# A change to a kernel

A Trainium2 kernel in raw Bass for eight cores. Each change is traced through the code before it is run; then its result is given, and at the end why.

## The inputs

The reference program's inputs, by name, type and shape, before any split over the cores:

~~~text
x: float32 [16, 256, 128]
ctx_1024: float32 [16, 64, 128]
mask_BxS2_bf0: bool [16, 64]
mask_BxS2_bk0: bool [16, 64]
g_xattn: float32 [2]
g_ffn: float32 [2]
L0_xattn_Wq: float32 [128, 128]
L0_xattn_bq: float32 [128]
L0_xattn_Wk: float32 [128, 128]
L0_xattn_bk: float32 [128]
L0_xattn_Wv: float32 [128, 128]
L0_xattn_bv: float32 [128]
L0_xattn_Wo: float32 [128, 128]
L0_xattn_bo: float32 [128]
L0_ffn_router_w: float32 [128, 4]
L0_ffn_router_b: float32 [4]
L0_ffn_w1: float32 [4, 128, 512]
L0_ffn_w3: float32 [4, 128, 512]
L0_ffn_w2: float32 [4, 512, 128]
L1_xattn_ln_x_w: float32 [128]
L1_xattn_ln_x_b: float32 [128]
L1_xattn_ln_l_w: float32 [128]
L1_xattn_ln_l_b: float32 [128]
L1_xattn_Wq: float32 [128, 512]
L1_xattn_Wkv: float32 [128, 1024]
L1_xattn_q_scale: float32 [64]
L1_xattn_k_scale: float32 [64]
L1_xattn_Wo: float32 [512, 128]
L1_xattn_ln_o_w: float32 [128]
L1_xattn_ln_o_b: float32 [128]
L1_ffn_Wg: float32 [8, 128]
L1_ffn_routing_bias: float32 [8]
L1_ffn_W1: float32 [8, 341, 128]
L1_ffn_W2: float32 [8, 341, 128]
L1_ffn_W3: float32 [8, 128, 341]
L1_ffn_Ws1: float32 [341, 128]
L1_ffn_Ws2: float32 [341, 128]
L1_ffn_Ws3: float32 [128, 341]
~~~

## The kernel

This version passes the check below. Parts that the changes do not touch are left out, as marked.

~~~python
from contextlib import ExitStack
import concourse.bass as bass
import numpy as np
from concourse import mybir
F32 = mybir.dt.float32
F32R = mybir.dt.float32r
I32 = mybir.dt.int32
U8 = mybir.dt.uint8
ACT = mybir.ActivationFunctionType
ALU = mybir.AluOpType
AX = mybir.AxisListType
P = 128
NCORES = 8
NB, NT, NCTX = 16 // NCORES, 256, 64
TOK, CTX = NB * NT, NB * NCTX
TILES = TOK // P
H0, C0 = 16, 8
H1, C1 = 8, 64
INNER = H1 * C1
KEYS = NT + NCTX
# ... lines 21 to 25 left out
LN_EPS = 1e-5
# ... lines 27 to 34 left out
class Layer:
    def __init__(self, name, experts, hidden, routed, top, g):
# ... lines 37 to 43 left out
        self.units = -(-self.hidden // P)
        self.width = [min(P, self.hidden - u * P) for u in range(self.units)]
        self.pattern, self.patterns = [], []
        for u in range(self.units):
            owners = [self.order[u * P + i][0] for i in range(self.width[u])]
            if self.shared and set(owners) == {0}:
                self.pattern.append(None)
                continue
# ... lines 52 to 55 left out
        self.gated = [u for u in range(self.units) if self.pattern[u] is not None]
    def gated_through(self, u):
        return sum(v <= u for v in self.gated)
    def spreads_at(self, u):
        return [p for p, v in enumerate(self.first_unit) if max(v, GATES_IN + 1) == u]
    @property
    def cols(self):
        return 2 * self.hidden + self.units * P
    def at(self, u):
        return u * 3 * P
    def unit_cols(self, u):
        return 2 * self.width[u] + P
# ... lines 68 to 76 stand in the diff
SEL_COLS = (len(L0.patterns) + len(L1.patterns)) * P
SEL_ROWS = P
WA_COLS = 3 * INNER
def pieces(cols, step):
    return [(at, min(step, cols - at)) for at in range(0, cols, step)]
def by_units(L, n):
    return [(L.at(u), sum(L.unit_cols(v) for v in range(u, min(u + n, L.units)))) for u in range(0, L.units, n)]
W0_UNITS, W1_UNITS = 2, 3
W0_PIECES, WA_PIECES, W1_PIECES = by_units(L0, W0_UNITS), pieces(WA_COLS, WA_COLS // 2), by_units(L1, W1_UNITS)
W0_EARLY, W0_NEXT, W1_IN_L0, W1_IN_START = 11, 4, 5, 5
def constants():
    inv = (1.0 / np.float32(10000.0) ** (np.arange(0, C0, 2, dtype=np.float32) / C0)).astype(np.float32)
    t = np.arange(NT, dtype=np.float32)[:, None] * inv[None, :]
# ... lines 90 to 93 left out
    scale = np.float32(C0 ** -0.5)
    rope = np.concatenate([cos[:, :NCTX], sin[:, :NCTX], cos[:, QPOS:] * scale, sin[:, QPOS:] * scale], 1)
    eye = np.eye(P, dtype=np.float32)
# ... lines 97 to 102 left out
    for L in (L0, L1):
# ... lines 104 to 153 left out
def build(nc, ins, out):
    ctx = ExitStack()
    ds = bass.ds
    with ctx:
        def sb(name, shape, dt=F32, scope=ctx):
            return scope.enter_context(nc.sbuf_tensor(name, shape, dt))
# ... lines 160 to 162 left out
        eye = sb("eye", [P, P])
# ... lines 164 to 170 left out
        stat, mv = sb("stat", [P, TILES, 6]), sb("mv", [P, TILES, 2])
        rs, nmr = sb("rs", [P, 3, TILES]), sb("nmr", [P, TILES])
# ... lines 173 to 175 left out
        g2 = sb("g2", [P, TILES, P], F32R)
# ... lines 177 to 185 left out
        act_t = sb("act_t", [P, 2, TOK], scope=scope_b)
# ... lines 187 to 192 left out
        gT = sb("gT", [P, TOK], F32R, scope=scope_b)
# ... lines 194 to 219 left out
        lat32 = sb("lat32", [P, TOK], scope=scope_c)
        kv_hi, kv_lo = (sb(n, [P, TOK], F32R, scope=scope_c) for n in ("kv_hi", "kv_lo"))
# ... lines 222 to 237 left out
        bank = [ctx.enter_context(nc.psum_tensor(f"bank{i}", [P, 512], F32)) for i in range(8)]
# ... lines 239 to 241 left out
        def col(name):
            k = FIRST["cols"][0] + COLS.index(name)
            return first[:, k:k + 1]
# ... lines 245 to 261 left out
        r_given, r_made = sem("variances_given"), sem("inverse_roots_made")
# ... lines 263 to 272 left out
        c_xn, c_xn1, c_lat, c_t, c_tl, c_hi, c_lo, c_proj, c_qk, c_sq, c_ss, c_v, c_rq, c_kcn, c_kn, c_turned, c_tq, c_tk = (
# ... lines 274 to 276 left out
        c_s, c_sm, c_nb, c_exp, c_rd, c_pn, c_pt, c_p0, c_p1, c_p2, c_pv, c_o, c_y, c_yd = (sem(n) for n in (
            "c_scores", "c_masked", "c_bias", "c_exp", "c_sum_reciprocals", "c_p_normed", "c_p_turned", "c_pT0",
            "c_pT1", "c_pT2", "c_pv", "c_oT", "c_y", "c_y_read"))
        class FfnSems:
            def __init__(self, L):
                self.rows, self.turned, self.x_hi, self.x_lo, self.logits, self.shifted, self.gate_exp, self.gates, \
                    self.gates_turned, self.gT, self.up, self.silu, self.h, self.gated, self.hi, self.lo, self.down, \
                    self.spread, self.y_read, self.y_turned, self.x = (sem(f"{L.name}_{n}") for n in (
                        "rows", "turned", "x_hi", "x_lo", "logits", "shifted", "gate_exp", "gates", "gates_turned",
# ... lines 286 to 305 stand in the diff
        QK_TILES = [w for w in WORK if w[0] == "p" and w[1] != "v"]
        V_TILES = [w for w in WORK if w[0] == "p" and w[1] == "v"]
        TQ, TK = [w for w in WORK if w[0] == "tq"], [w for w in WORK if w[0] in ("tc", "tk")]
        TURNS = [w for w in WORK if w[0] in ("tq", "tc", "tk")]
        PROJECTED = [w for w in WORK if w[0] == "p"]
        KEPT = [w for w in QK_TILES if w not in START[:2]]
        def read_of(w):
            if w[0] == "p":
                return (c_v, V_TILES.index(w) + 1) if w[1] == "v" else (c_sq, QK_TILES.index(w) + 1)
# ... lines 315 to 317 left out
        def bank_of(w):
            return bank[START_BANK[w] if w in START else 5 + REST.index(w) % 2]
        def sum_at(kind, t):
            return 1 + 4 * (t // 2) + 2 * (kind == "k") + t % 2
        SLOTS = NB * 4
        AHEAD = 2
        PT_BANKS = (2, 3, 7)
        N_BANKS, L_BANKS = (7, 3), (1, 3)
        SCORE_BANKS = {(m, t): {(0, 1): (2, 7), (1, 0): (4, 3)}.get((m, t), (0, 1)) for m in range(SLOTS) for t in range(2)}
        MIDDLE_BY_ACT = SLOTS - 2
# ... lines 328 to 331 left out
        def _(sp):
# ... lines 333 to 336 left out
            for n, (at, width) in enumerate(W0_PIECES):
# ... lines 338 to 346 left out
                sp.dma_start(w0_raw[:, at:at + width], ins["w0"][:, at:at + width]).then_inc(w0_loaded[n], 16)
            sp.dma_start(wo1[:, :, :], ins["wo1"]).then_inc(late_loaded, 16)
            for n, (at, width) in enumerate(WA_PIECES):
                sp.dma_start(wa_raw[:, at:at + width], ins["wa"][:, at:at + width]).then_inc(wa_loaded[n], 16)
            for n, (at, width) in enumerate(W1_PIECES):
                sp.dma_start(w1_raw[:, at:at + width], ins["w1"][:, at:at + width]).then_inc(w1_loaded[n], 16)
# ... lines 353 to 358 left out
        def _(pool):
# ... lines 360 to 362 left out
            def inverse_root(to, v, n, own_count, mul=1.0, add=LN_EPS, least=None):
                if least is None:
                    ins_ = pool.tensor_scalar(to, v, mul, add, ALU.mult, ALU.add)
                else:
                    ins_ = pool.tensor_scalar(to, v, least, None, ALU.max)
                ins_.then_inc(pool_own, 1)
                pool.wait_ge(pool_own, own_count)
                return pool.tensor_tensor(to, to, minus_half[:, 0:1].to_broadcast([P, n]), ALU.pow)
            def w1_lo_part(u):
                pool.wait_ge(w1_hi_made, u + 1)
                lo_part(w1_raw, w1_hi, w1_lo, L1.at(u), L1.unit_cols(u)).then_inc(w1_lo_made, 1)
# ... lines 374 to 386 left out
            def w0_lo_part(u):
                pool.wait_ge(w0_hi_made, u + 1)
                lo_part(w0_raw, w0_hi, w0_lo, L0.at(u), L0.unit_cols(u)).then_inc(w0_lo_made, 1)
# ... lines 390 to 394 left out
            pool.wait_ge(r_given, 1)
            inverse_root(rs[:, 1, 1:4], mv[:, 1:4, 1], 3, 2).then_inc(r_made, 1)
# ... lines 397 to 399 left out
            pool.tensor_tensor(barred[:, :], barred[:, :], C("barred"), ALU.add).then_inc(pool_own, 1)
# ... lines 401 to 403 left out
            pool.tensor_copy(eye_r[:, :], eye[:, :]).then_inc(a_eye_r, 1)
# ... lines 405 to 420 left out
            pool.wait_ge(r_given, 2)
            inverse_root(rs[:, 1, :], mv[:, :, 1], TILES, 7).then_inc(r_made, 1)
            pool.wait_ge(S_OF[L0.name].rows, 1)
            for u in range(W0_EARLY, W0_EARLY + W0_NEXT):
                w0_lo_part(u)
            pool.wait_ge(S_OF[L0.name].gates, 1)
            for u in range(W0_EARLY + W0_NEXT, L0.units):
# ... lines 428 to 430 left out
            for u in range(L0.units):
                h_low(L0, u)
                if u >= L0.units - W1_IN_L0:
                    w1_lo_part(u - L0.units + W1_IN_L0)
# ... lines 435 to 449 stand in the diff
                    pool.wait_ge(c_rq, 1)
                w1_lo_part(u)
            for m in range(SLOTS):
                for t in range(2):
                    p_normed(m, t)
                for u in rest[m * len(rest) // SLOTS:(m + 1) * len(rest) // SLOTS]:
                    w1_lo_part(u)
            pool.wait_ge(r_given, 5)
            inverse_root(rs[:, 1, 0:2], c_mv[:, :, 1], 2, 12).then_inc(r_made, 1)
            pool.wait_ge(r_given, 6)
            inverse_root(rs[:, 1, 2:4], mv[:, 2:4, 1], 2, 13).then_inc(r_made, 1)
            for u in range(L1.units):
                h_low(L1, u)
        @block.tensor
        def _(pe):
            def keep_clock_up(n, spare=wo1[:, :, :], to=0, parts=4):
                for _ in range(n):
                    pe.matmul(bank[to][:, 0:parts * P], eye[:, :], spare[:, 0:parts, :].rearrange("p a b -> p (a b)"),
                              start=True, stop=True)
            def pass_a():
# ... lines 470 to 502 left out
                pe.matmul(bank[5][0:1, 128:256], col("bv"), wA[:, 5, :], start=True, stop=True).then_inc(a_bv, 1)
# ... lines 504 to 506 left out
                pe.transpose(bank[6][:, 256:256 + CTX], ctxr[:, :], eye[:, :]).then_inc(c_ct, 1)
# ... lines 508 to 523 left out
                for k, done in ((0, a_pT0), (1, a_pT1)):
                    pe.wait_ge(done, 1)
# ... lines 526 to 541 left out
            def c_context(n):
                to, w0 = ((bank[C_BANKS[0]], INNER), (bank[C_BANKS[1]], 2 * INNER))[n]
                pe.wait_ge(*((S_OF[L0.name].silu, L0.units - 1), (S_OF[L0.name].h, L0.units - 2))[n])
                for q, (xt, wt) in enumerate(((ctx_hi, wa_hi), (ctx_hi, wa_lo), (ctx_lo, wa_hi))):
                    mm = pe.matmul(to[:, :], xt[:, :], wt[:, w0:w0 + INNER], start=(q == 0), stop=(q == 2))
                mm.then_inc(c_kvc, 1)
            def ffn(L, w_hi, w_lo, split_done):
                S, G = S_OF[L.name], L.gates
                def logits():
                    pe.wait_ge(S.x_lo, 1)
                    r0 = 0 if L is L0 else 2 * E0
                    for t in range(TILES):
                        o, part = t * 2 * L.E, slice(t * P, (t + 1) * P)
                        pe.matmul(bank[X_BANK][:, o:o + 2 * L.E], xs_hi[:, part], rw_r[:, r0:r0 + 2 * L.E],
                                  start=True, stop=False, skip_group_check=True)
                        mm = pe.matmul(bank[X_BANK][:, o:o + L.E], xs_lo[:, part], rw_r[:, r0:r0 + L.E],
                                       start=False, stop=True, skip_group_check=True)
# ... lines 559 to 570 stand in the diff
                    for n, ((to, at), q) in enumerate(steps):
                        if u == 0 and n == 4:
                            logits()
                        wt, xt = ((w_hi, xs_hi), (w_lo, xs_hi), (w_hi, xs_lo))[q]
                        mm = pe.matmul(to[0:w, :], wt[:, at:at + w], xt[:, :], start=(q == 0), stop=(q == 2))
                    mm.then_inc(S.up, 1)
# ... lines 577 to 582 stand in the diff
                        mm = pe.matmul(bank[Y_BANK][:, :], wt[0:w, at:at + P], ht[0:w, u % HS_BUFS, :],
                                       start=(u == 0 and q == 0), stop=(u == L.units - 1 and q == 2))
                    mm.then_inc(S.down, 1)
                if L is L0:
                    pe.wait_ge(a_rows, 1)
                pe.wait_ge(S.rows, 1)
                for t in range(TILES):
                    mm = pe.transpose(bank[X_BANK][:, t * P:(t + 1) * P], xn[:, t, :], eye[:, :])
                mm.then_inc(S.turned, 1)
                if L is L0:
                    pe.wait_ge(late_loaded, 16)
                keep_clock_up(1, wo1[:, :, :], A_BANKS[1], 2)
                pe.wait_ge(S.x_hi, 1)
                for u in range(L.units):
                    up(u)
# ... lines 598 to 604 stand in the diff
                            down(v)
                    for p in L.spreads_at(u):
                        pe.wait_ge(S.gT, 1)
                        if L is L0 and p == 0:
                            pe.wait_ge(sel_loaded, 16)
# ... lines 610 to 615 stand in the diff
                for v in range(L.units):
                    if L.down_slot(v) >= L.units:
                        if L is L0 and v >= L.units - 2:
                            c_context(v - L.units + 2)
                        down(v)
                for b in range(NB):
                    pe.wait_ge(S.y_read, b + 1)
                    for t in range(2):
                        a = b * NT + t * P
                        mm = pe.transpose(bank[Y_TURNED[b]][:, t * P:(t + 1) * P], acc[:, a:a + P], eye[:, :])
                    mm.then_inc(S.y_turned, 1)
            def c_work(w):
                to = bank_of(w)
                if w in REST:
                    n = REST.index(w)
                    pe.wait_ge(*(read_of(REST[n - 2]) if n >= 2 else ((c_tk, 3), (c_v, 1))[n]))
                else:
                    free = {("p", "k", 0): (S_OF[L0.name].x, NB), ("p", "v", 0): (c_tq, 1)}
                    if w in free:
                        pe.wait_ge(*free[w])
                if w[0] == "p":
                    _, kind, t = w
                    w0 = {"q": 0, "k": INNER, "v": 2 * INNER}[kind]
                    hi, lo = kv_hi[:, t * P:(t + 1) * P], kv_lo[:, t * P:(t + 1) * P]
                    if w[2] >= 2:
                        pe.wait_ge(c_lo, 2)
                    for q, (xt, wt) in enumerate(((hi, wa_hi), (hi, wa_lo), (lo, wa_hi))):
                        if q == 2 and w in START[:2]:
                            continue
                        mm = pe.matmul(to[:, :], xt, wt[:, w0:w0 + INNER], start=(q == 0), stop=(q == 2))
                    if w not in START[:2]:
                        mm.then_inc(c_proj, 1)
                    return
                _, b, c = w
                if w[0] == "o":
                    pe.wait_ge(c_o, 4 * b + 4)
                    for t in range(2):
                        for g in range(4):
                            mm = pe.matmul(to[:, t * P:(t + 1) * P], ocT[:, b, g, t * P:(t + 1) * P], wo1[:, g, :],
                                           start=(g == 0), stop=(g == 3))
                    mm.then_inc(c_y, 1)
                    return
                if w[0] == "tc":
                    pe.wait_ge(c_kcn, 1)
                    for k in range(4):
                        mm = pe.transpose(to[:, k * P:(k + 1) * P], kc32[:, k * P:(k + 1) * P], eye[:, :])
                else:
                    if w[0] == "tq":
                        pe.wait_ge(c_qk, KEPT.index(("p", "q", 2 * b + 1)) + 1)
                    else:
                        pe.wait_ge(c_kn, 3 if b else 1 + c // 2)
                    from_ = q32 if w[0] == "tq" else k32
                    for k in (0, 1):
                        for t in range(2):
                            mm = pe.transpose(to[:, k * NT + t * P:k * NT + (t + 1) * P],
                                              from_[:, 2 * b + t, (c + k) * P:(c + k + 1) * P], eye[:, :])
                mm.then_inc(c_turned, 1)
            def c_scores(m, t):
                b, g = divmod(m, 4)
                pe.wait_ge(c_tq, TQ.index(("tq", b, g // 2 * 2)) + 1)
                pe.wait_ge(c_tk, TK.index(("tk", b, g // 2 * 2)) + 1)
                if m < AHEAD:
                    if (m, t) == (1, 0):
                        pe.wait_ge(c_lat, 1)
                    if (m, t) == (1, 1):
                        pe.wait_ge(c_sm, 2)
                else:
                    pe.wait_ge(c_sm, 4 * m + 2 * t)
                for half in range(2):
                    part = slice(64 * half, 64 * half + 64)
                    pe.matmul(bank[SCORE_BANKS[m, t][half]][:, 0:KEYS], qcT[part, b, g, t * P:(t + 1) * P], kcT[part, b, g, :],
                              start=True, stop=True).then_inc(c_s, 1)
            def c_turn_p(m, kt):
# ... lines 689 to 695 left out
                at = kt * P if kt < 2 or b == 0 else KEYS - P
                r = P if kt < 2 or b == 1 else NCTX
                for it in range(4):
                    t, half = divmod(it, 2)
                    to = half * NT + t * P
                    mm = pe.transpose(bank[PT_BANKS[kt]][0:r, to:to + P], sc[:, m % 3, it, at:at + r], eye[:, :])
                mm.then_inc(c_pt, 1)
            def c_values(m):
# ... lines 704 to 706 left out
                pe.wait_ge(c_v, V_TILES.index(("p", "v", 2 * b + 1)) + 1)
# ... lines 708 to 718 left out
            def turn_rows(b):
# ... lines 720 to 722 left out
                for to, done in ((N_BANKS[b], c_t), (L_BANKS[b], c_tl)):
                    if done is c_t or to != N_BANKS[b]:
                        for t in range(2):
                            mm = pe.transpose(bank[to][:, t * P:(t + 1) * P], xn[:, 2 * b + t, :], eye[:, :])
                        mm.then_inc(done, 1)
            def pass_c():
                turn_rows(0)
                keep_clock_up(1, parts=2, to=2)
                pe.wait_ge(c_hi, 1)
                for w in START[:2]:
                    c_work(w)
                pe.wait_ge(c_lo, 1)
                for _, _, t in START[:2]:
# ... lines 736 to 738 left out
                for w in START[2:]:
                    c_work(w)
                c_scores(0, 0)
                c_scores(0, 1)
                for w in RAMP:
# ... lines 744 to 767 stand in the diff
            keep_clock_up(4, wA[:, 0:4, :])
            pe.wait_ge(rw_ready, 1)
            pe.wait_ge(c_clo, 1)
            ffn(L0, w0_hi, w0_lo, lambda u: pe.wait_ge(w0_lo_made, u + 1))
            keep_clock_up(4, to=1)
            pass_c()
            keep_clock_up(8)
            ffn(L1, w1_hi, w1_lo, lambda u: pe.wait_ge(w1_lo_made, u + 1))
        @block.scalar
        def _(act):
            def hi_part(raw, hi, at, width):
                return act.copy(hi[:, at:at + width], raw[:, at:at + width])
            def w0_hi_part(u):
                act.wait_ge(w0_loaded[u // W0_UNITS], 16)
                hi_part(w0_raw, w0_hi, L0.at(u), L0.unit_cols(u)).then_inc(w0_hi_made, 1)
            def w1_hi_part(u):
                act.wait_ge(w1_loaded[u // W1_UNITS], 16)
                hi_part(w1_raw, w1_hi, L1.at(u), L1.unit_cols(u)).then_inc(w1_hi_made, 1)
            def pass_a():
# ... lines 787 to 789 left out
                act.dma_start(eye[:, :], ins["eye"]).then_inc(eye_loaded, 16)
# ... lines 791 to 805 left out
                act.activation(omT[:, :], bank[0][:, 0:NB], ACT.Identity, scale=1.0 / NCTX).then_inc(a_mean, 1)
                act.wait_ge(c_ct, 1)
                act.activation(ctx32[:, :], bank[6][:, 256:256 + CTX], ACT.Identity, scale=col("ln_x_w"),
                               bias=col("ln_x_b")).then_inc(c_c32, 1)
                act.wait_ge(a_mean, 2)
                act.copy(om_rows[:, :, :], omT[:, :].unsqueeze(2).to_broadcast([P, NB, P])).then_inc(a_om, 1)
                act.wait_ge(c_c32, 1)
                act.copy(ctx_hi[:, :], ctx32[:, :]).then_inc(c_chi, 1)
                for g in range(4):
                    part = slice(4 * g, 4 * g + 4)
                    act.wait_ge(a_sm, g + 1)
                    act.activation(pr[:, part, :], sm[:, part, :], ACT.Exp).then_inc(a_exp, 1)
# ... lines 818 to 820 left out
                act.copy(pT[:, 0:4, :].rearrange("p a b -> p (a b)"), bank[5][:, :]).then_inc(a_pT0, 1)
                act.copy(oT[:, :, 0:P - NCTX], omT[:, :].unsqueeze(2).to_broadcast([P, NB, P - NCTX])).then_inc(a_ou, 1)
                for u in range(hi_early + 3, L0.units):
                    w0_hi_part(u)
                act.wait_ge(a_nmr, 1)
                for t in (0, 2):
                    ins_ = act.activation(xn[:, t, :], x[:, t, :], ACT.Identity, scale=rs[:, 1, t:t + 1],
                                          bias=nmr[:, t:t + 1])
                ins_.then_inc(a_rows, 1)
            def ffn(L):
                S, E, G = S_OF[L.name], L.E, L.gates
                def silu(u):
                    w = L.width[u]
# ... lines 834 to 840 stand in the diff
                    if L.pattern[u] is not None:
                        act.wait_ge(S.gated, L.gated_through(u))
                    if u >= HS_BUFS:
                        act.wait_ge(S.down, u - HS_BUFS + 1)
                    act.copy(h_hi[0:w, u % HS_BUFS, :], h32[0:w, u % H_BUFS, :]).then_inc(S.hi, 1)
                act.wait_ge(S.turned, 1)
                act.copy(xs_hi[:, :], bank[X_BANK][:, :]).then_inc(S.x_hi, 1)
                if L is L0:
                    for n, piece in enumerate(WA_PIECES):
                        act.wait_ge(wa_loaded[n], 16)
                        hi_part(wa_raw, wa_hi, *piece).then_inc(wa_hi_made, 1)
                act.wait_ge(S.shifted, 1)
                act.activation(gex[:, :, 0:E], lgd[:, :, 0:E], ACT.Exp).then_inc(S.gate_exp, 1)
                for u in range(L.units):
# ... lines 855 to 861 stand in the diff
                    if L is L0:
                        for v in (2 * u - 2, 2 * u - 1):
                            if 0 <= v < L1.units:
                                w1_hi_part(v)
                for v in range(L.units):
                    if L.high_slot(v) >= L.units:
                        h_high(v)
                if L is L0:
                    act.wait_ge(c_kvc, 1)
                    act.activation(sq[:, 1, :], bank[C_BANKS[0]][:, :], ACT.Square).then_inc(c_ctx_read, 1)
                    act.copy(kc32[:, :], bank[C_BANKS[0]][:, :]).then_inc(c_ctx_read, 1)
                    act.activation(warm[:, :], tg[:, 0:1], ACT.Exp)
                act.wait_ge(S.down, L.units)
                for b in range(NB):
                    part = slice(b * NT, (b + 1) * NT)
                    act.copy(acc[:, part], bank[Y_BANK][:, part]).then_inc(S.y_read, 1)
            def c_context_in():
                act.wait_ge(c_kvc, 2)
                act.copy(vc32[:, :], bank[C_BANKS[1]][:, :]).then_inc(c_ctx_read, 1)
# ... lines 881 to 889 stand in the diff
                if n >= 1:
                    act.wait_ge(c_ss, n)
                act.activation(sq[:, n % 2, :], bank_of(w)[:, :], ACT.Square).then_inc(c_sq, 1)
            def c_work(w):
                from_ = bank_of(w)
                if w[0] == "p":
                    _, kind, t = w
                    act.wait_ge(c_proj, PROJECTED.index(w) + 1)
                    if kind == "v":
                        act.copy(v32[:, t, :], from_[:, :]).then_inc(c_v, 1)
                        return
                    act.copy((q32 if kind == "q" else k32)[:, t, :], from_[:, :]).then_inc(c_qk, 1)
                    if w in REST:
                        c_square(w)
                    return
                if w[0] == "o":
                    return
                _, b, c = w
                act.wait_ge(c_turned, TURNS.index(w) + 1)
                if w[0] == "tq":
                    act.copy(qcT[:, b, c:c + 2, :].rearrange("p a b -> p (a b)"), from_[:, :]).then_inc(c_tq, 1)
                elif w[0] == "tc":
                    for k in range(NB):
                        ins_ = act.activation(kcT[:, k, :, NT:KEYS],
                                              from_[:, :].rearrange("p (c j) -> p c j", c=4)[:, :, k * NCTX:(k + 1) * NCTX],
                                              ACT.Copy, scale=qks[:, 0:1])
                    ins_.then_inc(c_tk, 1)
                else:
                    act.activation(kcT[:, b, c:c + 2, 0:NT], from_[:, :].rearrange("p (c j) -> p c j", c=2), ACT.Copy,
                                   scale=qks[:, 0:1]).then_inc(c_tk, 1)
            def c_exps(m, t):
                b, g = divmod(m, 4)
                small = smalls[m % 3]
                act.wait_ge(c_nb, 2 * m + t + 1)
                for it in (2 * t, 2 * t + 1):
                    s_ = sc[:, m % 3, it, :]
                    at = (1 + 4 * b + t) * H1 + 2 * g + it % 2
                    ins_ = act.activation(s_, s_, ACT.Exp, scale=rqb[:, 1, at:at + 1], bias=small[:, 1, it:it + 1],
                                          accum_out=small[:, 2, it:it + 1])
                ins_.then_inc(c_exp, 1)
            def c_p_in(m):
                b = m // 4
                if m >= 2:
                    act.wait_ge(c_pv, m - 1)
                act.wait_ge(c_pt, 3 * m + 1)
                act.copy(pcT[:, m % 2, 0, :], bank[PT_BANKS[0]][:, :]).then_inc(c_p0, 1)
                if m >= MIDDLE_BY_ACT:
                    act.wait_ge(c_pt, 3 * m + 2)
                    act.copy(pcT[:, m % 2, 1, :], bank[PT_BANKS[1]][:, :]).then_inc(c_p1, 1)
                act.wait_ge(c_pt, 3 * m + 3)
                part = slice(NCTX * b, NCTX * (b + 1))
                act.copy(pcT[part, m % 2, 2, :], bank[PT_BANKS[2]][part, :]).then_inc(c_p2, 1)
            def c_o_in(m):
                b, g = divmod(m, 4)
                act.wait_ge(c_pv, m + 1)
                act.copy(ocT[:, b, g, :], bank[4][:, 0:NT]).then_inc(c_o, 1)
            def pass_c():
                c_context_in()
                c_inputs(0)
                act.wait_ge(c_xn, 2)
                for t in (2, 3):
                    ins_ = act.activation(xn[:, t, :], x[:, t, :], ACT.Identity, scale=rs[:, 1, t:t + 1],
                                          bias=nmr[:, t:t + 1])
# ... lines 953 to 962 stand in the diff
                for w in RAMP:
                    c_work(w)
                c_exps(0, 1)
                c_exps(1, 0)
                c_exps(1, 1)
                for m in range(SLOTS):
                    first, second, third = beside(m)
# ... lines 970 to 987 stand in the diff
            ffn(L1)
        @block.vector
        def _(dve):
            done = [0]
            def link(ins_):
                done[0] += 1
                ins_.then_inc(own, 1)
                dve.wait_ge(own, done[0])
            def rsqrt(v, n, mul=1.0, add=LN_EPS, least=None, buf=rs, at=0):
                if least is None:
                    link(dve.tensor_scalar(buf[:, 0, at:at + n], v, mul, add, ALU.mult, ALU.add))
                else:
                    link(dve.tensor_scalar(buf[:, 0, at:at + n], v, least, None, ALU.max))
                a, y, s = (buf[:, k, at:at + n] for k in range(3))
                link(dve.tensor_scalar(y.bitcast(I32), a.bitcast(I32), -0.5, float(MAGIC), ALU.mult, ALU.add))
# ... lines 1003 to 1013 left out
            def row_stats(tiles, given=False):
# ... lines 1015 to 1019 left out
                if given:
                    ins_.then_inc(r_given, 1)
                else:
                    link(ins_)
            def root_made(n, at, count):
                dve.wait_ge(r_made, count)
# ... lines 1026 to 1036 left out
            def pass_a():
                dve.memset(g2[:, :, :].bitcast(F32), 0.0).then_inc(a_zero, 1)
# ... lines 1039 to 1046 left out
                ins_.then_inc(r_given, 1)
# ... lines 1048 to 1068 left out
                dve.tensor_tensor(qT[:, :, :], qr1[:, :, :], qr2[:, :, :], ALU.add).then_inc(a_q, 1)
# ... lines 1070 to 1076 left out
                dve.tensor_tensor(line[:, 2 * P:3 * P], bank[5][0:1, 128:256], line[:, 0:P], ALU.add).then_inc(a_line, 1)
# ... lines 1078 to 1084 left out
                for g in range(4):
                    part = slice(4 * g, 4 * g + 4)
# ... lines 1087 to 1112 left out
                ins_.then_inc(S_OF[L0.name].rows, 1)
            def ffn(L):
                S, E, G, sh = S_OF[L.name], L.E, L.gates, L.shared
                hot = ghot[:, :, sh:sh + E]
                def route():
# ... lines 1118 to 1120 left out
                    bias, tri = ("router_b", "tri0") if L is L0 else ("routing_bias", "tri1")
# ... lines 1122 to 1124 left out
                    dve.tensor_tensor(d, l, gred[:, 0, :].unsqueeze(2).to_broadcast([P, TILES, E]), ALU.subtract)\
                       .then_inc(S.shifted, 1)
# ... lines 1127 to 1133 left out
                    link(dve.tensor_tensor(gt, gt, eq, ALU.add))
                    link(dve.tensor_reduce(hot, gt, AX.X, ALU.add))
# ... lines 1136 to 1138 left out
                    link(dve.tensor_reduce(gred[:, 1, :], hot, AX.X, ALU.add))
# ... lines 1140 to 1142 left out
                        dve.tensor_copy(ghot[:, :, 0:1], tg[:, L.g:L.g + 1].unsqueeze(1).to_broadcast([P, TILES, 1]))
                    link(dve.tensor_tensor(hot, hot, gred[:, 2, :].unsqueeze(2).to_broadcast([P, TILES, E]), ALU.mult))
                    link(dve.tensor_copy(g2[:, :, 0:G], ghot[:, :, 0:G]))
                    dve.tensor_tensor(g2[:, :, G:2 * G], ghot[:, :, 0:G], g2[:, :, 0:G].bitcast(F32), ALU.subtract)\
# ... lines 1147 to 1153 stand in the diff
                    h = h32[0:w, u % H_BUFS, :]
                    if L.pattern[u] is None:
                        ins_ = dve.scalar_tensor_tensor(out=h, in0=a, scalar=tg[0:w, L.g:L.g + 1], in1=b,
                                                        op0=ALU.mult, op1=ALU.mult)
# ... lines 1158 to 1160 left out
                def gate(u):
# ... lines 1162 to 1167 left out
                    dve.tensor_tensor(h, h, bank[G_BANKS[p % 2]][0:w, :], ALU.mult).then_inc(S.gated, 1)
# ... lines 1169 to 1179 left out
                if L is L0:
# ... lines 1181 to 1183 left out
            def residual(L, b):
# ... lines 1185 to 1187 left out
                y = bank[Y_TURNED[b]][:, 0:NT].rearrange("p (t d) -> p t d", t=2)
                dve.tensor_tensor(xs, y, xs, ALU.add).then_inc(S.x, 1)
            def c_setup_all():
                for b in range(NB):
                    dve.memset(key_row[:, b, 0:NT], 0.0)
                    dve.tensor_scalar(key_row[:, b, NT:KEYS], kmask[:, b, :], 1.0, -NEG / 2, ALU.subtract, ALU.mult)
                for k, name in enumerate(("ln_o_w", "ln_o_b")):
                    dve.tensor_scalar(lno[:, k, :], row(name), tg[:, 1:2], None, ALU.mult)
                link(dve.tensor_scalar(qks[:, :], col("q_scale"), col("k_scale"), float(C1 ** 0.5), ALU.mult, ALU.mult))
            def c_low(b):
# ... lines 1198 to 1208 stand in the diff
                dve.tensor_reduce(ss[:, n, :], source.rearrange("p (h c) -> p h c", h=H1), AX.X, ALU.add)\
                   .then_inc(c_ss, 1)
            def c_work(w):
                if w[0] == "p" and w[1] != "v":
                    n = QK_TILES.index(w)
                    dve.wait_ge(c_sq, n + 1)
                    c_sum(sum_at(w[1], w[2]), sq[:, n % 2, :])
            def scaled(to, keys, n, h0=0, h1=H1):
                inv = rqb[:, 1, n * H1 + h0:n * H1 + h1].unsqueeze(2).to_broadcast([P, h1 - h0, C1])
                part = slice(h0 * C1, h1 * C1)
                of_heads = lambda a: a[:, part].rearrange("p (h c) -> p h c", c=C1)
                return dve.tensor_tensor(of_heads(to), of_heads(keys), inv, ALU.mult)
            def c_norms(b):
                n0, n1 = (1, 5) if b == 0 else (5, 9)
                dve.wait_ge(c_ss, n1)
                rsqrt(ss[:, n0:n1, :].rearrange("p j h -> p (j h)"), (n1 - n0) * H1, least=1e-24, buf=rqb, at=n0 * H1)
# ... lines 1225 to 1236 left out
            def c_masked(m, t):
                b, g = divmod(m, 4)
                small = smalls[m % 3]
                if m >= 3:
                    dve.wait_ge(c_pt, 3 * (m - 2))
                for half in range(2):
                    it = 2 * t + half
                    dve.wait_ge(c_s, 4 * m + it + 1)
                    dve.tensor_tensor_reduce(sc[:, m % 3, it, :], bank[SCORE_BANKS[m, t][half]][:, 0:KEYS], key_row[:, b, :], 1.0, NEG,
                                             ALU.add, ALU.max, small[:, 0, it:it + 1]).then_inc(c_sm, 1)
                dve.wait_ge(c_sm, 4 * m + 2 * t + 2)
                r = rqb[:, 1, :].rearrange("p (j h) -> p j h", h=H1)[:, 1 + 4 * b + t, 2 * g:2 * g + 2]
                dve.scalar_tensor_tensor(out=small[:, 1, 2 * t:2 * t + 2], in0=small[:, 0, 2 * t:2 * t + 2],
                                         scalar=-1.0, in1=r, op0=ALU.mult, op1=ALU.mult).then_inc(c_nb, 1)
            def c_reciprocals(m, t):
                small = smalls[m % 3]
                part = slice(2 * t, 2 * t + 2)
                dve.wait_ge(c_exp, 2 * m + t + 1)
                dve.reciprocal(small[:, 3, part], small[:, 2, part]).then_inc(c_rd, 1)
            def c_p_in(m):
                if m >= 2:
                    dve.wait_ge(c_pv, m - 1)
                dve.wait_ge(c_pt, 3 * m + 2)
                dve.tensor_copy(pcT[:, m % 2, 1, :], bank[PT_BANKS[1]][:, :]).then_inc(c_p1, 1)
            def c_y_stats(b):
# ... lines 1262 to 1272 left out
                else:
                    ins_.then_inc(r_given, 1)
                    dve.wait_ge(r_given, 5)
# ... lines 1276 to 1280 left out
            def c_add(b):
                r = rsqrt(c_mv[:, :, 1], 2) if b == 0 else root_made(2, 0, 5)
                dve.wait_ge(c_yd, b + 1)
                for t in range(2):
                    ins_ = dve.scalar_tensor_tensor(out=tile(2 * b + t), in0=yn[:, t, :], scalar=r[:, t:t + 1],
                                                    in1=tile(2 * b + t), op0=ALU.mult, op1=ALU.add)
                link(ins_)
                row_stats((2 * b, 2 * b + 1), given=b == 1)
            def pass_c():
                for b in range(NB):
                    residual(L0, b)
                    dve.wait_ge(S_OF[L0.name].x, b + 1)
# ... lines 1293 to 1295 left out
                dve.scalar_tensor_tensor(out=nmr[:, 2:4], in0=mv[:, 2:4, 0], scalar=-1.0, in1=r,
                                         op0=ALU.mult, op1=ALU.mult).then_inc(c_xn, 1)
                c_low(0)
                for w in START[:4]:
# ... lines 1300 to 1332 stand in the diff
                    if m == SLOTS - 2:
                        c_add(0)
                rows_in(slice(0, 2))
                c_y_stats(1)
                c_add(1)
            pass_a()
            ffn(L0)
# ... lines 1340 to 1357 left out
~~~

## The check

Each version is built for the chip and then run in the instruction-level simulator with its race detector on. The run must end, and the outputs must be finite and agree with the reference within bounds. A version can fail by a data race, a semaphore race, a deadlock, NaN or inf, wrong values, a read of memory that it has not written, or a refusal by the build. The simulator fills memory that was never written with NaN and refuses most reads of bytes that still belong to an earlier tile.

## Change 1, to the kernel above

~~~diff
--- before.py
+++ after.py
@@ -68,9 +68,9 @@
     def high_slot(self, u):
         return u + 1 if u < self.gated[0] else max(u + 1, GATES_IN + 2)
     def down_slot(self, u):
-        return u + 3 if u < self.gated[0] else max(u + 3, GATES_IN + 3 + (u - self.gated[0] + 1) // 2)
+        return u + 4 if u < self.gated[0] else max(u + 3, GATES_IN + 3 + (u - self.gated[0] + 1) // 2)
 H_BUFS, HS_BUFS = 6, 4
-GATES_IN = 2
+GATES_IN = 3
 L0 = Layer("f0", E0, F0, E0, K0, 2)
 L1 = Layer("f1", E1 + 1, F1, E1, K1, 3)
 SEL_AT = {L0.name: 0, L1.name: len(L0.patterns) * P}
@@ -286,20 +286,23 @@
                         "gT", "up", "silu", "h", "gated", "hi", "lo", "down", "spread", "y_read",
                         "y_turned", "x"))
         S_OF = {L0.name: FfnSems(L0), L1.name: FfnSems(L1)}
-        A_BANKS, B_BANKS, Y_BANK, X_BANK = (0, 1), (2, 3, 6), 4, 7
+        A_BANKS, B_BANKS, Y_BANK, X_BANK = (1, 0), (3, 2, 6), 4, 7
         G_BANKS = (5, X_BANK)
+        def a_bank(u):
+            return bank[A_BANKS[u] if u < 2 else Y_BANK if u == 2 else A_BANKS[(u + 1) % 2]]
+        def b_bank(u):
+            return bank[B_BANKS[u] if u < 3 else X_BANK if u == 3 else B_BANKS[(u - 1) % 3]]
         Y_TURNED = (X_BANK, 5)
-        C_BANKS = (A_BANKS[L0.units % 2], B_BANKS[(L0.units - 3) % 3])
+        C_BANKS = (A_BANKS[(L0.units + 1) % 2], B_BANKS[(L0.units - 1) % 3])
         START = [("p", "k", 0), ("p", "k", 1), ("p", "q", 0), ("p", "q", 1), ("tq", 0, 0), ("tc", 0, 0), ("tq", 0, 2),
                  ("p", "v", 0), ("tk", 0, 0), ("tk", 0, 2)]
         START_BANK = dict(zip(START, (5, 2, 6, 4, 6, 1, 4, 6, 0, 5)))
         RAMP = [("p", "v", 1)]
         BESIDE_SLOT = {0: ([], [("p", "k", 2), ("p", "k", 3)], []),
                        1: ([], [("p", "q", 2), ("p", "q", 3)], [("tq", 1, 0), ("tq", 1, 2)]),
-                       2: ([], [], [("tk", 1, 0)]),
-                       3: ([], [("tk", 1, 2), ("p", "v", 2), ("p", "v", 3)], []),
+                       2: ([], [("p", "v", 2), ("p", "v", 3)], [("tk", 1, 0), ("tk", 1, 2)]),
                        4: ([], [("o", 0, 0)], [])}
-        LATE_SCORES = (2, 3)
+        EARLY = [("p", "k", 2)]
         END = [("o", 1, 0)]
         REST = RAMP + [w for both in BESIDE_SLOT.values() for part in both for w in part] + END
         WORK = START + REST
@@ -435,15 +438,15 @@
             rest = list(range(W1_IN_L0 + W1_IN_START, L1.units))
             pool.wait_ge(c_ss, 1)
             inverse_root(rqb[:, 1, 0:H1], ss[:, 0, :], H1, 8, least=1e-24).then_inc(pool_own, 1)
+            for b in range(NB):
+                pool.wait_ge(r_given, 3 + b)
+                inverse_root(rs[:, 1, 2 * b:2 * b + 2], mv[:, 2 * b:2 * b + 2, 1], 2, 10 + b, 1.0 + LN_EPS,
+                             LN_EPS * LN_EPS).then_inc(r_made, 1)
             pool.wait_ge(c_ctx_read, 2)
             pool.wait_ge(pool_own, 9)
             keys = kc32[:, :].rearrange("p (h c) -> p h c", h=H1)
             pool.tensor_tensor(keys, keys, rqb[:, 1, 0:H1].unsqueeze(2).to_broadcast([P, H1, C1]), ALU.mult)\
                 .then_inc(c_kcn, 1)
-            for b in range(NB):
-                pool.wait_ge(r_given, 3 + b)
-                inverse_root(rs[:, 1, 2 * b:2 * b + 2], mv[:, 2 * b:2 * b + 2, 1], 2, 10 + b, 1.0 + LN_EPS,
-                             LN_EPS * LN_EPS).then_inc(r_made, 1)
             pool.wait_ge(c_lo, 1)
             for u in range(W1_IN_L0, W1_IN_L0 + W1_IN_START):
                 if u == W1_IN_L0 + 3:
@@ -559,12 +562,14 @@
                     mm.then_inc(S.logits, 1)
                 def up(u):
                     w = L.width[u]
-                    if u >= len(A_BANKS):
-                        pe.wait_ge(S.silu, u - len(A_BANKS) + 1)
-                    if u >= len(B_BANKS):
-                        pe.wait_ge(S.h, u - len(B_BANKS) + 1)
+                    if u >= 3:
+                        pe.wait_ge(S.silu, u - 2 if u < 5 else u - 1)
+                    if u == 3:
+                        pe.wait_ge(S.shifted, 1)
+                    if u >= 4:
+                        pe.wait_ge(S.h, u - 3 if u < 7 else u - 2)
                     split_done(u)
-                    a, b = (bank[A_BANKS[u % 2]], L.at(u)), (bank[B_BANKS[u % 3]], L.at(u) + w)
+                    a, b = (a_bank(u), L.at(u)), (b_bank(u), L.at(u) + w)
                     steps = [(to, q) for to in (a, b) for q in range(3)]
                     if u == 0:
                         steps.sort(key=lambda step: step[1] == 2)
@@ -577,6 +582,8 @@
                 def down(u):
                     w, at = L.width[u], L.at(u) + 2 * L.width[u]
                     pe.wait_ge(S.hi, u + 1)
+                    if u == 0:
+                        pe.wait_ge(S.silu, 3)
                     for q, (wt, ht) in enumerate(((w_hi, h_hi), (w_lo, h_hi), (w_hi, h_lo))):
                         if q == 2:
                             pe.wait_ge(S.lo, u + 1)
@@ -598,7 +605,7 @@
                     if u == GATES_IN:
                         pe.wait_ge(S.gates, 1)
                         for t in range(TILES):
-                            mm = pe.transpose(bank[X_BANK][:, t * P:(t + 1) * P], g2[:, t, :].bitcast(F32), eye[:, :])
+                            mm = pe.transpose(bank[G_BANKS[0]][:, t * P:(t + 1) * P], g2[:, t, :].bitcast(F32), eye[:, :])
                         mm.then_inc(S.gates_turned, 1)
                     for v in range(L.units):
                         if L.down_slot(v) == u:
@@ -610,6 +617,8 @@
                         if p >= len(G_BANKS):
                             last = max(v for v in L.gated if L.pattern[v] == p - len(G_BANKS))
                             pe.wait_ge(S.gated, L.gated_through(last))
+                        if p == 1:
+                            pe.wait_ge(S.h, 4)
                         at = SEL_AT[L.name] + p * P
                         pe.matmul(bank[G_BANKS[p % 2]][:, :], sel[:, at:at + P], gT[:, :], start=True,
                                   stop=True).then_inc(S.spread, 1)
@@ -744,24 +753,33 @@
                     c_work(w)
                 c_scores(1, 0)
                 c_scores(1, 1)
+                for w in EARLY:
+                    c_work(w)
+                pe.wait_ge(c_v, 2)
+                keep_clock_up(2, to=5)
                 for m in range(SLOTS):
                     first, second, third = beside(m)
                     for w in first:
                         c_work(w)
-                    if m + AHEAD < SLOTS and m not in LATE_SCORES:
+                    if m + AHEAD < SLOTS and m not in (2, 3):
                         c_scores(m + AHEAD, 0)
                     for kt in range(3):
                         c_turn_p(m, kt)
                     for w in second:
-                        c_work(w)
-                    if m + AHEAD < SLOTS and m not in LATE_SCORES:
+                        if w not in EARLY:
+                            c_work(w)
+                    if m == 3:
+                        c_scores(4, 1)
+                    elif m + AHEAD < SLOTS and m != 2:
                         c_scores(m + AHEAD, 1)
                     c_values(m)
                     for w in third:
                         c_work(w)
-                    if m in LATE_SCORES:
-                        c_scores(m + AHEAD, 0)
-                        c_scores(m + AHEAD, 1)
+                    if m == 2:
+                        c_scores(4, 0)
+                    if m == 3:
+                        c_scores(5, 0)
+                        c_scores(5, 1)
                 for w in END:
                     c_work(w)
             pass_a()
@@ -834,7 +852,7 @@
                     act.wait_ge(S.up, u + 1)
                     if u >= 2:
                         act.wait_ge(S.h, u - 1)
-                    act.activation(act_t[0:w, u % 2, :], bank[A_BANKS[u % 2]][0:w, :], ACT.Silu).then_inc(S.silu, 1)
+                    act.activation(act_t[0:w, u % 2, :], a_bank(u)[0:w, :], ACT.Silu).then_inc(S.silu, 1)
                 def h_high(u):
                     w = L.width[u]
                     act.wait_ge(S.h, u + 1)
@@ -855,7 +873,7 @@
                     silu(u)
                     if u == GATES_IN:
                         act.wait_ge(S.gates_turned, 1)
-                        act.copy(gT[:, :], bank[X_BANK][:, :]).then_inc(S.gT, 1)
+                        act.copy(gT[:, :], bank[G_BANKS[0]][:, :]).then_inc(S.gT, 1)
                     for v in range(L.units):
                         if L.high_slot(v) == u:
                             h_high(v)
@@ -881,9 +899,8 @@
             def c_inputs(b):
                 part = slice(b * NT, (b + 1) * NT)
                 act.wait_ge(c_t, b + 1)
-                for to, done in ((kv_hi, c_hi), (lat32, c_lat))[0:b + 1]:
-                    act.activation(to[:, part], bank[N_BANKS[b]][:, 0:NT], ACT.Identity, scale=col("ln_l_w"),
-                                   bias=col("ln_l_b")).then_inc(done, 1)
+                act.activation(kv_hi[:, part], bank[N_BANKS[b]][:, 0:NT], ACT.Identity, scale=col("ln_l_w"),
+                               bias=col("ln_l_b")).then_inc(c_hi, 1)
             def c_square(w):
                 n = QK_TILES.index(w)
                 act.wait_ge(c_proj, PROJECTED.index(w) + 1)
@@ -953,10 +970,12 @@
                 ins_.then_inc(c_xn1, 1)
                 for w in START[:4]:
                     c_square(w)
-                for w in START[2:7]:
+                for w in START[2:4]:
+                    c_work(w)
+                c_inputs(1)
+                for w in START[4:7]:
                     c_work(w)
                 c_work(("tk", 0, 0))
-                c_inputs(1)
                 c_work(("tk", 0, 2))
                 c_work(("p", "v", 0))
                 c_exps(0, 0)
@@ -970,18 +989,21 @@
                     for w in first:
                         c_work(w)
                     c_p_in(m)
-                    if m + AHEAD < SLOTS and m not in LATE_SCORES:
+                    if m == 3:
+                        c_exps(4, 0)
+                        c_exps(4, 1)
+                    elif m + AHEAD < SLOTS and m != 2:
                         c_exps(m + AHEAD, 0)
                     for w in second:
                         c_work(w)
-                    if m + AHEAD < SLOTS and m not in LATE_SCORES:
+                    if m + AHEAD < SLOTS and m not in (2, 3):
                         c_exps(m + AHEAD, 1)
                     c_o_in(m)
                     for w in third:
                         c_work(w)
-                    if m in LATE_SCORES:
-                        c_exps(m + AHEAD, 0)
-                        c_exps(m + AHEAD, 1)
+                    if m == 3:
+                        c_exps(5, 0)
+                        c_exps(5, 1)
             pass_a()
             ffn(L0)
             pass_c()
@@ -1147,7 +1169,7 @@
                        .then_inc(S.gates, 1)
                 def hidden(u):
                     w = L.width[u]
-                    a, b = act_t[0:w, u % 2, :], bank[B_BANKS[u % 3]][0:w, :]
+                    a, b = act_t[0:w, u % 2, :], b_bank(u)[0:w, :]
                     dve.wait_ge(S.silu, u + 1)
                     if u >= H_BUFS:
                         dve.wait_ge(S.lo, u - H_BUFS + 1)
@@ -1198,11 +1220,14 @@
                 part = slice(b * NT, (b + 1) * NT)
                 if b == 0:
                     dve.wait_ge(c_tl, 1)
-                    link(dve.tensor_scalar(lat32[:, part], bank[L_BANKS[b]][:, 0:NT], col("ln_l_w"), col("ln_l_b"),
-                                           ALU.mult, ALU.add))
+                dve.wait_ge(c_hi, b + 1)
+                lat = dve.tensor_scalar(lat32[:, part], bank[L_BANKS[b]][:, 0:NT], col("ln_l_w"), col("ln_l_b"),
+                                        ALU.mult, ALU.add)
+                if b == 0:
+                    link(lat)
                 else:
+                    lat.then_inc(c_lat, 1)
                     dve.wait_ge(c_lat, 1)
-                dve.wait_ge(c_hi, b + 1)
                 dve.tensor_tensor(kv_lo[:, part], lat32[:, part], kv_hi[:, part].bitcast(F32), ALU.subtract)\
                    .then_inc(c_lo, 1)
             def c_sum(n, source):
@@ -1300,33 +1325,42 @@
                     c_work(w)
                 c_norms(0)
                 scaled_keys(0)
+                c_low(1)
                 c_masked(0, 0)
                 c_masked(0, 1)
                 c_reciprocals(0, 0)
                 c_masked(1, 0)
                 c_reciprocals(0, 1)
-                c_low(1)
                 c_masked(1, 1)
                 c_reciprocals(1, 0)
                 c_reciprocals(1, 1)
                 for m in range(SLOTS):
                     first, second, third = beside(m)
-                    if m in LATE_SCORES:
+                    if m == 3:
                         c_p_in(m)
+                        c_masked(4, 1)
+                        c_reciprocals(4, 0)
+                        c_reciprocals(4, 1)
+                        for t in range(2):
+                            c_masked(5, t)
+                        for t in range(2):
+                            c_reciprocals(5, t)
+                        continue
                     if m + AHEAD < SLOTS:
                         c_masked(m + AHEAD, 0)
-                    if m < MIDDLE_BY_ACT and m not in LATE_SCORES:
+                    if m < MIDDLE_BY_ACT and m != 2:
                         c_p_in(m)
-                    if m + AHEAD < SLOTS:
+                    if m + AHEAD < SLOTS and m != 2:
                         c_masked(m + AHEAD, 1)
                         c_reciprocals(m + AHEAD, 0)
                     for w in first + second + third:
                         c_work(w)
                     if m == 1:
                         c_norms(1)
-                    if m + AHEAD < SLOTS:
+                    if m + AHEAD < SLOTS and m != 2:
                         c_reciprocals(m + AHEAD, 1)
                     if m == 1:
+                        c_p_in(2)
                         scaled_keys(1)
                     if m == SLOTS - 3:
                         c_y_stats(0)
~~~

### Trace

**1. The hunks, in order.**
- `down_slot`: ungated units go from `u + 3` to `u + 4`. `GATES_IN` goes 2 to 3, which also moves `high_slot` and `spreads_at`.
- Bank tables: new `a_bank`, `b_bank`, `C_BANKS`; `BESIDE_SLOT` loses slot 3; `EARLY` replaces `LATE_SCORES`.
- Pool: the two `inverse_root` calls on `r_given` 3 and 4 move ahead of `c_kcn`.
- PE ffn: new waits in `up` and `down(0)`; gates turn into bank 5; spread 1 waits `S.h` 4.
- PE pass c: k2 is early, spare matmuls go to bank 5, scores 4 and 5 are reordered.
- ACT: `a_bank`, gT from bank 5, `c_inputs(1)` earlier and writing `kv_hi` only, exps reordered.
- DVE: `b_bank`, `lat32` for both halves, `c_low(1)` earlier, masks and `c_p_in(2)` reordered.

**2. A banks.** u=0,1,2,3,4,5 give banks 1,0,4,1,0,1.
- Reuses: u3 takes u0's bank and needs silu 1; the code waits `u - 2` = 1. u4 waits 2 for u1's bank. u5 waits 4 for u3's. u6 waits 5 for u4's.
- The last trips keep the two-apart pattern with `u - 1`. The silu increment sits on the reading activation, so every reuse closes.

**3. B banks.** u=0..7 give 3,2,6,7,3,2,6,3.
- u4 waits h 1, u5 h 2, u6 h 3, and u7 (over u4's bank 3) h 5 = `u - 2`. All match.
- u3 takes bank 7, the logits bank, and waits `S.shifted`. Could an unshifted read of the logits remain? The shown subtract is the one that increments, and ACT's Exp reads `lgd`. The first lines of `route` are left out, but `d` and the later work use on-chip copies as far as printed.
- Is there a cycle on `shifted`? ACT waits it before any silu, so DVE must reach it before `hidden(0)`.

**4. Bank 4 shared by up(2) and the down sums.** Does `down(0)` clear an unread A? `pe.wait_ge(S.silu, 3)` orders the read of u2 first. `down_slot(0)` is 4 if ungated and 6 if gated, both after `up(2)`. For L1, bank 4's earlier reader is `c_o_in`; `END` waits `c_o` 8 before the rows exist.

**5. Gates and spreads.** The gate transpose now fills bank 5 and ACT copies it to gT. Spread 0 overwrites bank 5 after `S.gT`. Spread 1 overwrites bank 7 after `S.h` 4, which is `hidden(3)`'s read. In L1, bank 5's previous content is o(1,0), which DVE consumes before the new rows.

**6. Slots with GATES_IN 3, gated from unit 0.**
- High slots: units 0 to 4 at 5, unit 5 at 6. Down slots: 6,7,7,8,8,9,9.
- `h_high(4)` at ACT slot 5 waits down 1, at PE slot 6 after `up(6)`. `up(6)` needs silu 5 and h 3, both available without `h_high(4)`.
- `h_high(5)` at slot 6 waits down 2, at PE slot 7; `up(7)` needs silu 6 and h 5, also available.
- `hidden(6)` waits lo 1, which follows `h_high(0)`. From v=6 on, `v + 3` rules and the lag is steady.
- With g0 > 0 the down order stays ascending: unit g0-1 sits at g0+3 and unit g0 at max(g0+3, 6).
- Open point: a spread p=2 at slot 4 waits for pattern 0's gates. If DVE gated only after `hidden(5)`, that would block. The DVE loop and `first_unit` are in left-out lines, so this is not settled.

**7. C_BANKS.** The first is `A_BANKS[(units+1)%2]`, the bank of unit units-2, guarded by silu units-1. The second is `B_BANKS[(units-1)%3]`, the bank of unit units-3, guarded by h units-2. Both match. The first is the same physical bank as before; the second may differ. If it were bank 2, `keep_clock_up(1, parts=2, to=2)` would need ACT's vc32 copy finished. The unit count and `turn_rows`' waits are left out, so there is no finding.

**8. Pool.** The counts run 8, 9, then 10 and 11. `inverse_root(..., 10, ...)` waits for ten increments, all made by Pool. The later wait for 9 is already met, and still covers the `rqb` power. Does `r_given` 3 or 4 need `c_kcn`? Those come from the residuals, before any START transpose that waits `c_kcn`, so there is no cycle.

**9. The latent halves.** `turn_rows(1)` writes bank 3 (both tables name it). ACT reads it and gives c_hi 2. DVE waits `c_hi` 2, reads bank 3, increments `c_lat`, waits it, then forms `kv_lo`. So ACT and DVE never read bank 3 together, as the Trainium skill's PSUM page requires for two engines on one bank and quadrant. `c_scores(1, 0)`, which writes bank 3, waits `c_lat` 1, now after both reads. For b=0 the extra earlier `c_hi` 1 wait depends only on ACT and bank 7.
ACT's `c_inputs(1)` comes after q0 and q1. The printed PE body leaves room for `turn_rows(1)` only in the left-out lines before `START[2:]`, so `c_t` 2 does not wait on the later reads.

**10. REST banks.** v1 5, k2 6, k3 5, q2 6, q3 5, tq10 6, tq12 5, v2 6, v3 5, tk10 6, tk12 5, o00 6, o10 5.
- k2 early waits `c_v` 1 and `c_lo` 2. DVE reaches `c_low(1)` before the first mask, so PE is not stuck.
- The spare matmuls write bank 5 after `c_v` 2, v1's read, and k3 restarts that bank.
- PROJECTED and TURNS indices follow the same order on PE and ACT.

**11. Slots 1 to 4.**
- DVE slot 1 ends with `c_p_in(2)`, waiting c_pt 8, then `scaled_keys(1)`. PE slot 2 does `c_turn_p(2)` before tk10, and `c_reciprocals(2, 1)` came in DVE slot 0. The tk10 wait on `c_kn` 3 comes after, so no cycle.
- PE slot 2: v2, v3, values(2), tk10, tk12, scores(4,0) with c_sm 16, already made in slot 1.
- DVE slot 2 masks (4,0). PE slot 3 turns p 3 and scores (4,1) on c_sm 18.
- DVE slot 3: `c_p_in(3)`, mask (4,1), reciprocals 4, masks 5. ACT slot 3 gives exps (4,0) and (4,1) before `c_o_in(3)`. PE scores(5,0) needs c_sm 20, (5,1) needs 22, both produced.
- Slot 4: scores(6,0) waits 24, met by mask (5,1). Every counter rises in (m, t) order, and `continue` skips no work that slot 3 owns.
- Masks 5 reuse `sc[:, 2]` and small 2 after c_pt 9, which is `c_turn_p(2)`.

**12. Forecast.** No printed line shows a missing order or a cycle. The riskiest new access is DVE's read of bank 3 beside ACT's; `dve.wait_ge(c_hi, b + 1)` and the moved `c_lat` increment close it. The residual doubt is a deadlock in the left-out gate order, then a bank conflict through the second context bank. A pass is the likelier outcome.

Verdict before the run: it passes the check (chance of passing: 74 in 100).

### Result

The version passed the check.

## Why change 1 passed

A near version deadlocked:

~~~text
DeadlockException: Deadlock detected!
simulate(): machine quiescent with 37 timeline(s) still parked — deadlock:
  core 0 I-1861: parked on SemWait { wait: SyncWait { sync_type: semaphore, id: 201, ant_name: Some("c_bias"), wait_mode: sem_ge_imm, wait_value: Some(1), wait_reg: None }, receive_overhead_ns: 8 }
  core 0 I-233: parked on SemWait { wait: SyncWait { sync_type: semaphore, id: 203, ant_name: Some("c_sum_reciprocals"), wait_mode: sem_ge_imm, wait_value: Some(1), wait_reg: None }, receive_overhead_ns: 35 }
[cut]
~~~

From that version to this one:

~~~diff
--- before.py
+++ after.py
@@ -1219,5 +1219,6 @@
             def c_low(b):
                 part = slice(b * NT, (b + 1) * NT)
-                dve.wait_ge(c_tl, b + 1)
+                if b == 0:
+                    dve.wait_ge(c_tl, 1)
                 dve.wait_ge(c_hi, b + 1)
                 lat = dve.tensor_scalar(lat32[:, part], bank[L_BANKS[b]][:, 0:NT], col("ln_l_w"), col("ln_l_b"),
~~~

The easiest place to break is the second latent half in `c_low(1)`. `N_BANKS` is `(7, 3)` and `L_BANKS` is `(1, 3)`, so for b=1 both names mean bank 3. In `turn_rows`, `if done is c_t or to != N_BANKS[b]` therefore skips the second transpose, and `c_tl` is incremented once only, for b=0.

The near version waited `c_tl` ≥ `b + 1`, that is 2 for b=1, a value no instruction reaches. The new order puts `c_low(1)` before `c_masked(0, 0)`, so DVE stops before any mask. Then `c_bias` never reaches 1, which is the wait of I-1861, matching `c_exps(0, 0)`, and `c_sum_reciprocals` never reaches 1, the wait of I-233. DVE's own entry is not among the lines printed, but the two versions differ only in this wait, so the run that passed shows it to be the root.

`if b == 0:` removes that wait. Order still holds: ACT's `c_inputs(1)` waits `c_t` 2, reads bank 3, gives `c_hi` 2; DVE waits `c_hi` 2 before its read. That also keeps two engines off bank 3 at once. The deciding rule, a wait above all increments, comes from the code.

In the kernel before the change, b=1 waited `c_lat`, filled by ACT, and never `c_tl`.

The trace in hindsight. Step 9 decided it: it ordered the bank 3 reads by `c_hi` 2 and `c_lat`. It did not count `c_tl`, nor note that `turn_rows(1)` skips the second transpose, so the exact wait that killed the near version went untested. Recounted bank sequences, slots and semaphore values hold; 

Steps 6, 7 and 8 rested partly on left-out lines: DVE's gate order, the unit count, and the source of `r_given` 3 and 4; step 5's reader of o(1,0) and step 9's place for `turn_rows(1)` also lie there. The passing run settles the doubts of steps 6 and 7 for this simulator and these shapes; a run on a chip: not run.

To carry over. When a read moves from one engine to another and two bank names may coincide, count the increments each semaphore really gets under the producer's skip condition before trusting a wait indexed by the loop variable.
